# A change to a kernel

A Trainium2 kernel in Tile. Each change is traced through the code before it is run; then its result is given, and at the end why.

## The inputs

The reference program's inputs, by name, type and shape:

~~~text
x: float32 [3125, 256]
src: int32 [50000]
dst: int32 [50000]
edge_attr_2: float32 [50000, 2]
L0_gnn_W_forward: float32 [64, 256]
L0_gnn_W_reverse: float32 [64, 256]
L0_gnn_attn_forward: float32 [1, 4, 64]
L0_mix_Wq: float32 [4, 256, 256]
L0_mix_Wk: float32 [4, 256, 256]
L0_mix_Wv: float32 [4, 256, 256]
L0_mix_Wo: float32 [4, 256, 256]
L0_mix_bo: float32 [4, 256]
L0_mix_ln1_g: float32 [4, 256]
L0_mix_ln1_b: float32 [4, 256]
L0_mix_W1: float32 [4, 256, 1024]
L0_mix_b1: float32 [4, 1024]
L0_mix_W2: float32 [4, 1024, 256]
L0_mix_b2: float32 [4, 256]
L0_mix_ln2_g: float32 [4, 256]
L0_mix_ln2_b: float32 [4, 256]
L0_ffn_gate_w: float32 [256, 8]
L0_ffn_gate_b: float32 [8]
L0_ffn_W1: float32 [8, 256, 512]
L0_ffn_b1: float32 [8, 512]
L0_ffn_W2: float32 [8, 512, 256]
L0_ffn_b2: float32 [8, 256]
L1_gnn_weight: float32 [512, 256]
L1_gnn_bias: float32 [256]
L1_mix_w_qkv: float32 [256, 768]
L1_mix_b_qkv: float32 [768]
L1_mix_kln_g: float32 [32]
L1_mix_kln_b: float32 [32]
L1_mix_vln_g: float32 [32]
L1_mix_vln_b: float32 [32]
L1_mix_w1: float32 [256, 256]
L1_mix_b1: float32 [256]
L1_mix_w2: float32 [256, 256]
L1_mix_b2: float32 [256]
L1_ffn_Wr: float32 [256, 8]
L1_ffn_br: float32 [8]
L1_ffn_W1: float32 [8, 256, 256]
L1_ffn_b1: float32 [8, 256]
L1_ffn_g1: float32 [8, 256]
L1_ffn_be1: float32 [8, 256]
L1_ffn_m1: float32 [8, 256]
L1_ffn_v1: float32 [8, 256]
L1_ffn_W2: float32 [8, 256, 256]
L1_ffn_b2: float32 [8, 256]
L1_ffn_g2: float32 [8, 256]
L1_ffn_be2: float32 [8, 256]
L1_ffn_m2: float32 [8, 256]
L1_ffn_v2: float32 [8, 256]
L1_ffn_Wo: float32 [8, 256, 256]
L1_ffn_bo: float32 [8, 256]
~~~

## The kernel

This version passes the check below. Parts that the changes do not touch are left out, as marked.

~~~python
from contextlib import ExitStack, contextmanager
import concourse.bass as bass
import concourse.tile as tile
from concourse import mybir
from concourse.masks import make_identity
from concourse._compat import with_exitstack
F32 = mybir.dt.float32
I32 = mybir.dt.int32
AF = mybir.ActivationFunctionType
ALU = mybir.AluOpType
AX = mybir.AxisListType
N, E, D = 3125, 50000, 256
P = 125
NT = N // P
# ... lines 15 to 17 left out
FF = 1024
NF = FF // 128
NE = 8
EH = 512
# ... lines 22 to 46 left out
def bc(ap, axis, n):
    a = ap.unsqueeze(axis)
    shape = list(a.shape)
    shape[axis] = n
    return a.to_broadcast(shape)
Q = 128
LAST = N - (NT - 1) * Q
NPAD = NT * Q
QB = 108
# ... lines 56 to 62 left out
ME = 256
HB = EH // 128
MT = (2 * N + NE * (ME - 1)) // ME
ST = -(-N // ME) * ME
# ... lines 67 to 117 left out
    X = pre.tile([Q, NT, D], F32, name="X", tag="X")
    nc.gpsimd.memset(X[:, NT - 1, :], 0.0)
    for t0, n in TG:
# ... lines 121 to 125 left out
def node_dma(eng, sb, dr, t0, n, store=False):
    m = n if t0 + n < NT else n - 1
    parts = []
    if m:
        parts.append((sb[:, 0:m, :], dr[t0 * Q:(t0 + m) * Q, :].rearrange("(t p) c -> p t c", p=Q)))
    if m < n:
        parts.append((sb[0:LAST, m, :], dr[(NT - 1) * Q:N, :]))
    for a, b in parts:
        if store:
            eng.dma_start(b, a)
        else:
            eng.dma_start(a, b)
@with_exitstack
def fast_path(ctx: ExitStack, tc: tile.TileContext, i, out, ident, flag, X):
    nc = tc.nc
    const = ctx.enter_context(tc.tile_pool(name="fconst", bufs=1))
    psum = ctx.enter_context(tc.tile_pool(name="fpsum", bufs=1, space=bass.MemoryType.PSUM))
    dram = ctx.enter_context(tc.tile_pool(name="fdram", bufs=1, space=bass.MemoryType.DRAM))
    stat = ctx.enter_context(tc.tile_pool(name="fstat", bufs=3))
    def ps(kind, shape):
        return psum.tile(shape, F32, name=kind, tag=kind, bufs=2)
    iota = const.tile([Q, Q], F32, name="iota", tag="iota")
    nc.gpsimd.iota(iota, pattern=[[1, Q]], base=0, channel_multiplier=0, allow_small_or_imprecise_dtypes=True)
# ... lines 149 to 151 left out
    earlier = const.tile([Q, Q], F32, name="earlier", tag="earlier")
    nc.gpsimd.memset(earlier, 1.0)
    nc.gpsimd.affine_select(out=earlier, in_=earlier, compare_op=ALU.is_gt, fill=0.0, base=0,
                            pattern=[[1, Q]], channel_multiplier=-1)
    below = const.tile([Q, NE, NE], F32, name="below", tag="below")
    nc.gpsimd.memset(below, 1.0)
    nc.gpsimd.affine_select(out=below, in_=below, compare_op=ALU.is_gt, fill=0.0, base=0,
                            pattern=[[1, NE], [-1, NE]], channel_multiplier=0)
# ... lines 160 to 165 left out
    src1 = const.tile([Q, NS], I32, name="src1", tag="src1")
    tq = const.tile([Q, QB], F32, name="tq", tag="tq")
# ... lines 168 to 174 left out
    def row_load(pool, name, a=0, n=None, **kw):
        lo, hi = _ROWS[name]
        lo += a
        n = hi - lo if n is None else n
        t = pool.tile([Q, n], F32, name=f"r_{name}", tag=f"r_{name}", **kw)
        nc.scalar.dma_start(t, i["rows"][:, lo:lo + n].to_broadcast([Q, n]))
        return t
    def rows(t):
        return LAST if t == NT - 1 else Q
    def width(t0, n):
        return (n - 1) * Q + rows(t0 + n - 1)
    def ln_stats(x, n):
        mv = stat.tile([Q, 5, 2], F32, name="mv", tag="mv")
        for t in range(n):
            st = stat.tile([Q, 6], F32, name="st", tag="st", bufs=4)
            nc.vector.bn_stats(st, x[:, t, :])
            nc.vector.bn_aggr(mv[:, t, :], st)
        rs = stat.tile([Q, 5], F32, name="rs", tag="rs")
        nc.scalar.activation(rs[:, 0:n], mv[:, 0:n, 1], AF.Sqrt, bias=eps5)
        nc.vector.reciprocal(rs[:, 0:n], rs[:, 0:n])
        return mv, rs
    def normed(dst, x, mv, rs, j):
        nc.vector.tensor_scalar(dst, x, mv[:, j, 0:1], rs[:, j:j + 1], op0=ALU.subtract, op1=ALU.mult)
# ... lines 198 to 205 left out
    def gather(dst, tab, idx, b):
        nc.gpsimd.indirect_dma_start(
            out=dst, out_offset=None, in_=tab[:, :],
            in_offset=bass.IndirectOffsetOnAxis(ap=idx[:, b:b + 1], axis=0))
    def one_hot(pool, b, n, tag="oh", bufs=2):
        oh = pool.tile([Q, 4, Q], F32, name="oh", tag=tag, bufs=bufs)
        nc.vector.tensor_tensor(oh[:, 0:n, :], bc(iota, 1, n), bc(tq[:, b:b + n], 2, Q), ALU.is_equal)
# ... lines 213 to 217 left out
    def queued():
        with ExitStack() as s:
            for eng in (nc.vector, nc.scalar, nc.tensor):
                last = next((x for x in reversed(nc.cur_bb.bb.instructions) if x.engine == eng.engine), None)
                if last is not None:
                    s.enter_context(tc.issue_after(last))
            yield
    def softmax_of(pool, lg):
        n = lg.shape[1]
        m = pool.tile([Q, n], F32, name="sm_m", tag="sm_m", bufs=2)
        nc.vector.tensor_reduce(m, lg, AX.X, ALU.max)
        nc.vector.tensor_tensor(lg, lg, bc(m, 2, NE), ALU.subtract)
        nc.scalar.activation(lg, lg, AF.Exp)
        s = pool.tile([Q, n], F32, name="sm_s", tag="sm_s", bufs=2)
        nc.vector.tensor_reduce(s, lg, AX.X, ALU.add)
# ... lines 233 to 235 left out
    def add_biases(pool, t0, n, cw, bt, tag="cwT", bufs=2):
# ... lines 237 to 246 left out
    def add_expert(py, cw, t):
        r = rows(t)
        nc.vector.scalar_tensor_tensor(X[0:r, t, :], py, cw, X[0:r, t, :], op0=ALU.mult, op1=ALU.add)
    slot = const.tile([Q, 2, NT], I32, name="slot", tag="slot")
    gate = const.tile([Q, 2, NT], F32, name="gate", tag="gate")
    used = const.tile([Q, NE], F32, name="used", tag="used")
    nc.gpsimd.iota(used, pattern=[[ST, NE]], base=0, channel_multiplier=0, allow_small_or_imprecise_dtypes=True)
# ... lines 254 to 261 stand in the diff
    g0tab = dram.tile([NPAD, C4], F32, name="g0tab", tag="g0tab")
    with ExitStack() as l0:
        wp = l0.enter_context(tc.tile_pool(name="w0", bufs=1))
        g0 = l0.enter_context(tc.tile_pool(name="g0", bufs=1))
        rowQ = g0.tile([Q, PB], I32, name="rowQ", tag="rowQ")
        cnt = g0.tile([Q, QB], F32, name="cnt", tag="cnt")
        mv1, rs1, mv2, rs2 = (g0.tile([Q, NT] + ([2] if k % 2 == 0 else []), F32, name=f"ln{k}", tag=f"ln{k}")
                              for k in range(4))
        nc.vector.memset(mv1, 0.0)
        table = dram.tile([NPAD, 136], F32, name="table", tag="table")
# ... lines 272 to 278 stand in the diff
        RC = 3
        RQ, RP = RC * CH // 4, RC * CH // 8
        FIRST, DONE = 0.0733, 0.81
        held = {}
        def read_edges(g, part):
            if g * RC >= NCH:
                return
            if part == 0:
                es = g0.tile([Q, RP, 24], F32, name="es", tag="es", bufs=3)
                srcI = g0.tile([Q, 4 * RQ], I32, name="srcI", tag="srcI", bufs=3)
                nil = g0.tile([Q, 4 * RQ], F32, name="nil", tag="nil", bufs=3)
# ... lines 290 to 293 left out
            at = g0.tile([Q, n], I32, name="at", tag="at", bufs=2)
# ... lines 295 to 297 left out
        def sort_edges(g):
            if g * RC >= NCH:
                return
            es, srcI, nil, _ = held[g * RC]
            a = g * RQ
            n = bc(cnt[:, a:a + RQ:2], 2, 12)
            sh = g0.tile([Q, 2, RP, 12], F32, name="sh", tag="vs", bufs=2)
            for k in range(1, 4):
                nc.vector.scalar_tensor_tensor(sh[:, min(k, 2) - 1], n, float(k), es[:, :, 3 * k:3 * k + 12],
                                               op0=ALU.is_equal, op1=ALU.mult)
                if k > 1:
                    nc.vector.tensor_tensor(sh[:, 0], sh[:, 0], sh[:, 1], ALU.add)
            nc.vector.scalar_tensor_tensor(es[:, :, 12:24], n, 4.0, es[:, :, 12:24], op0=ALU.is_ge, op1=ALU.mult)
# ... lines 311 to 313 left out
            own = g0.tile([Q, RQ, 4], F32, name="own", tag="own")
            nc.vector.tensor_tensor(own, bc(cnt[:, a:a + RQ], 2, 4), bc(iota[:, 0:4], 1, RQ), ALU.is_gt)
            own = own.rearrange("p b j -> p (b j)")
            nc.vector.tensor_scalar(nil, own, -1.0, 1e30, op0=ALU.add, op1=ALU.mult)
            nc.vector.scalar_tensor_tensor(own, src, -float(NPAD), own, op0=ALU.add, op1=ALU.mult)
            nc.vector.tensor_scalar(src1[:, 4 * a:4 * (a + RQ)], own, float(NPAD), None, op0=ALU.add)
        def quads_of_edges():
            def tmp(name, shape, dt=F32, tag="", p=Q):
                many = {"gt": 4, "acc0": 4, "oh": 2, "vs": 2}.get(tag, 1)
                return g0.tile([p] + shape, dt, name=name, tag=tag, bufs=many)
            P1 = Q - 3
            W = E // P1
            bI = tmp("bI", [RB], I32, tag="m0", p=1)
            nc.scalar.dma_start(bI, i["dst"].rearrange("(o b j) -> o b j", o=1, j=RE)[:, :, 0])
            dI = tmp("dI", [W + 1], I32, tag="gt", p=P1)
            nc.gpsimd.memset(dI[:, W:W + 1], NPAD)
# ... lines 330 to 332 left out
            sI = tmp("sI", [W], I32, tag="gt", p=P1)
# ... lines 334 to 340 left out
            for k in range(8):
                a = k * SEGM
                if k:
                    nc.gpsimd.dma_start(etab[a:a + 3 * W - 3 * k].rearrange("(p j) -> p j", p=1), ef[0:1, 3 * k:3 * W])
                    a += 3 * W - 3 * k
                q = 1 if k else 0
                nc.gpsimd.dma_start(etab[a:a + 3 * W * (P1 - q)].rearrange("(p j) -> p j", j=3 * W), ef[q:P1, :])
# ... lines 348 to 354 stand in the diff
            pb = ps("seg", [Q, RB])
            nc.tensor.matmul(pb, ones[0:1, :], bF, start=True, stop=True)
            bB = tmp("bB", [RB], tag="m0")
            nc.vector.tensor_copy(bB, pb)
            dF = tmp("dF", [W + 1], tag="gt", p=P1)
            nc.vector.tensor_copy(dF, dI)
            up = tmp("up", [W], tag="gt", p=P1)
            nc.vector.tensor_tensor(up, dF[:, 1:W + 1], dF[:, 0:W], ALU.is_ge)
            nc.vector.tensor_reduce(oks[0:P1, 1:2], up, AX.X, ALU.min)
            nid = tmp("nid", [NT], tag="h1")
            nc.gpsimd.iota(nid, pattern=[[Q, NT]], base=0, channel_multiplier=1, allow_small_or_imprecise_dtypes=True)
            nidI = tmp("nidI", [NT], I32, tag="h11")
            nc.gpsimd.iota(nidI, pattern=[[Q, NT]], base=0, channel_multiplier=1)
            lim = tmp("lim", [2, NT], tag="h2")
            for q, (a, z) in enumerate(SEEK):
                nc.gpsimd.memset(lim[:, 0, q:q + 1], float(a))
                nc.gpsimd.memset(lim[:, 1, q:q + 1], float(z - 1 if z < RB else z))
# ... lines 372 to 378 left out
            nc.vector.tensor_reduce(nb[:, 1:NT], low, AX.X, ALU.add)
            nc.vector.tensor_reduce(nb[:, 0:1], low0, AX.X, ALU.add)
# ... lines 381 to 383 left out
            nc.vector.tensor_tensor(good, nb, lim[:, 0, :], ALU.is_ge)
            nc.vector.tensor_tensor(lim[:, 1, :], nb, lim[:, 1, :], ALU.is_le)
            nc.vector.tensor_tensor(good, good, lim[:, 1, :], ALU.mult)
            nc.vector.tensor_reduce(oks[:, 0:1], good, AX.X, ALU.min)
            nc.vector.tensor_scalar(nb, nb, -1.0, 0.0, op0=ALU.add, op1=ALU.max)
            nbI = tmp("nbI", [NT], I32, tag="h5")
            drow = i["dst"].rearrange("(b j) -> b j", j=RE)
            got = []
            for k, (a, z) in enumerate(((0, 13), (13, 19), (19, NT))):
# ... lines 393 to 395 left out
                g = tmp("got", [z - a, RE], I32, tag="gt" if k else "vals0")
# ... lines 397 to 401 left out
            nc.gpsimd.memset(EC[:, NT:NT + 1], float(E))
            for a, g in got:
                z = a + g.shape[1]
                nc.vector.tensor_tensor(g, g, bc(nidI[:, a:z], 2, RE), ALU.is_lt)
                nc.vector.tensor_reduce(EC[:, a:z], g, AX.X, ALU.add)
            nc.vector.scalar_tensor_tensor(EC[:, 0:NT], nb, float(RE), EC[:, 0:NT], op0=ALU.mult, op1=ALU.add)
# ... lines 408 to 421 left out
            nc.vector.tensor_tensor(deg, mk[:, :, 3], EC[:, 0:NT], ALU.subtract)
# ... lines 423 to 425 left out
            nqI = tmp("nqI", [NT], I32, tag="h5")
# ... lines 427 to 437 left out
            nc.vector.tensor_scalar(oks[:, 2:3], tot[:, NT:NT + 1], float(QB * Q), None, op0=ALU.is_le)
            has = tmp("has", [NT], tag="h10")
            nc.vector.tensor_scalar(nid, nid, float(QB * Q), None, op0=ALU.add)
            nc.vector.tensor_scalar(has, nq, 0.5, None, op0=ALU.is_gt)
            to = tmp("to", [NT], tag="h2")
# ... lines 443 to 446 left out
            toI = tmp("toI", [NT], I32, tag="h5")
            for q in range(NT):
# ... lines 449 to 453 left out
                put = nc.gpsimd.indirect_dma_start(
# ... lines 455 to 489 left out
            eI = tmp("eI", [2, PB], I32, tag="acc0")
# ... lines 491 to 495 left out
            nc.vector.scalar_tensor_tensor(eF[:, 0, :], eF[:, 1, :], float(SEG), eF[:, 0, :], op0=ALU.mult, op1=ALU.add)
            nc.vector.tensor_copy(rowQ, eF[:, 0, :])
            tI = tmp("tI", [2, PB], I32, tag="acc0")
# ... lines 499 to 506 left out
            for w, (a, z, lo, hi) in enumerate(WINS):
                nc.gpsimd.memset(bk[:, 0, a // 2:z // 2 + 1], float(lo * Q))
                nc.gpsimd.memset(bk[:, 1, a // 2:z // 2 + 1], float((hi + 1) * Q))
# ... lines 510 to 512 left out
            nc.vector.tensor_tensor(chk[:, 0, :], ends[:, 0, :], bk[:, 0, :], ALU.is_ge)
            nc.vector.tensor_tensor(chk[:, 1, :], ends[:, 1, :], bk[:, 1, :], ALU.is_lt)
            nc.vector.tensor_reduce(oks[:, 3:4], chk.rearrange("p a b -> p (a b)"), AX.X, ALU.min)
            nc.vector.tensor_tensor(ends, ends, bc(bk[:, 0, :], 1, 2), ALU.subtract)
            le = tmp("le", [len(WINS), 2], tag="gt")
            for w0, w1, n in _runs([(z - a + 1) // 2 for a, z, _, _ in WINS]):
                a, z = WINS[w0][0] // 2, WINS[w1 - 1][1] // 2 + 1
                nc.vector.tensor_copy(le[:, w0:w1, 0], ends[:, 0, a:z:n])
                nc.vector.tensor_copy(le[:, w0:w1, 1], ends[:, 1, a + n - 1:z:n])
            wide = tmp("wide", [len(WINS)], tag="h2")
            nc.vector.tensor_tensor(wide, le[:, :, 1], le[:, :, 0], ALU.subtract)
            nc.vector.tensor_scalar(wide, wide, float(Q - 1), None, op0=ALU.is_le)
            nc.vector.tensor_reduce(oks[:, 4:5], wide, AX.X, ALU.min)
            rc = tmp("rc", [NC], tag="h5")
            nc.gpsimd.iota(rc, pattern=[[Q, NC]], base=0, channel_multiplier=1, allow_small_or_imprecise_dtypes=True)
            for k in range(NC):
                nc.vector.tensor_scalar(wide, le[:, :, 0], rc[:, k:k + 1], None, op0=ALU.is_le)
                nc.vector.scalar_tensor_tensor(mask[:, k, :], le[:, :, 1], rc[:, k:k + 1], wide, op0=ALU.is_ge,
                                               op1=ALU.mult)
            ok = tmp("ok", [1], tag="h6")
            nc.vector.tensor_reduce(ok, oks, AX.X, ALU.min)
# ... lines 534 to 536 left out
            nc.vector.tensor_reduce(ok1, pt, AX.X, ALU.min)
# ... lines 538 to 540 left out
        with ExitStack() as s:
            tmp = s.enter_context(tc.tile_pool(name="t0", bufs=1))
# ... lines 543 to 555 left out
            for t0, n in TG:
                mv, rs = ln_stats(X[:, t0:t0 + n, :], n)
                v = mv1[:, t0:t0 + n, 1]
                nc.vector.tensor_tensor(v, mv[:, 0:n, 1], rs[:, 0:n], ALU.mult)
                nc.vector.tensor_tensor(v, v, rs[:, 0:n], ALU.mult)
                tb = tmp.tile([Q, 5, 136], F32, name="tb", tag="tb", bufs=2)
                for j in range(n):
                    x = X[:, t0 + j, :]
                    normed(x, x, mv, rs, j)
# ... lines 565 to 567 left out
                    pm = ps("mm", [Q, 136])
                    product(pm, [xt[:, k, :] for k in range(KC)],
                            [wcat[:, k].rearrange("p a b -> p (a b)") for k in range(KC)])
                    nc.scalar.copy(tb[:, j, :], pm)
                nc.sync.dma_start(table[t0 * Q:(t0 + n) * Q, :].rearrange("(t p) c -> p t c", p=Q), tb[:, 0:n, :])
# ... lines 573 to 585 stand in the diff
            n, k = CH, 8
            q0, q1 = b0 // 4, b1 // 4
            es, _, nil, first = held[c]
            e3 = es.rearrange("p b (j f) -> p (b j) f", f=3)
            m = m2[c % 2]
            for h0 in range(b0, b1, 8):
                gt = gts.pop(h0)
                nc.vector.tensor_tensor(gt[:, 0:k].rearrange("p j (s c) -> p j s c", s=2),
                                        gt[:, 0:k].rearrange("p j (s c) -> p j s c", s=2),
                                        bc(e3[:, h0 - first:h0 - first + k, 1:3], 3, 68), ALU.mult)
# ... lines 596 to 599 left out
            nc.vector.tensor_tensor(sc, sc, bc(nil[:, b0 - first:b1 - first], 2, 4), ALU.add)
            cm = g0.tile([Q, 4], F32, name="cm", tag="cm", bufs=2)
            nc.vector.tensor_reduce(cm, sc.rearrange("p j h -> p h j"), AX.X, ALU.max)
# ... lines 603 to 605 left out
            m4 = g0.tile([4, 1], F32, name="m4", tag="m4", bufs=2)
            nc.vector.tensor_reduce(m4, pt, AX.X, ALU.max)
            dg = g0.tile([4, 4], F32, name="dg", tag="dg", bufs=2)
# ... lines 609 to 613 left out
            if c:
                nc.vector.tensor_tensor(Mall[:, c, :], pb, Mall[:, c - 1, :], ALU.max)
                R = g0.tile([Q, 4], F32, name="R", tag="R", bufs=2)
                nc.vector.tensor_tensor(R, Mall[:, c - 1, :], Mall[:, c, :], ALU.subtract)
# ... lines 618 to 620 left out
            w = g0.tile([Q, CH, 4], F32, name="w", tag="w", bufs=2)
            nc.vector.tensor_tensor(w[:, 0:n], sc, bc(Mall[:, c, :], 1, n), ALU.subtract)
            nc.scalar.activation(w[:, 0:n], w[:, 0:n], AF.Exp)
            yield
            oh = one_hot(g0, q0, q1 - q0)
            for h0 in range(b0, b1, 8):
                v = g0.tile([Q, 8, C4], F32, name="vals", tag="vals0")
# ... lines 628 to 633 left out
                vs = g0.tile([Q, 2, C4], F32, name="vs", tag="vs", bufs=2)
                nc.vector.tensor_tensor(vs, v4[:, :, 0, :], v4[:, :, 1, :], ALU.add)
                yield
                for b in range(h0 // 4, h0 // 4 + 2):
# ... lines 638 to 643 left out
                    if b == z:
                        to_buckets(w_, open_seg.pop(w_), c, R, z == WINS[w_][1])
                yield
        def to_buckets(w, sg, c, R, ends):
            for q, mask in shares(w):
                if q not in open_acc:
                    open_acc[q] = (g0.tile([Q, C4], F32, name="acc0", tag="acc0", bufs=4), c)
                    ac = open_acc[q][0]
                    if mask is None:
# ... lines 653 to 655 left out
                else:
# ... lines 657 to 661 left out
                    if mask is None:
# ... lines 663 to 665 left out
                if ends and w == OF_BUCKET[q][-1]:
                    nc.sync.dma_start(g0tab[q * Q:(q + 1) * Q, :], open_acc.pop(q)[0])
# ... lines 668 to 670 left out
        def fetch(c, half):
            if c < NCH:
                h0 = c * CH + 8 * half
                gt = g0.tile([Q, 8, 136], F32, name="gt", tag="gt", bufs=4)
                _, srcI, _, first = held[c]
# ... lines 676 to 698 left out
        def mixer():
            deviations(mv1, rs1, 0, NT)
            begun = None
            for l in range(L):
# ... lines 703 to 707 left out
                w1 = wp.tile([Q, KC, FF], F32, name="w1", tag="w1")
                nc.sync.dma_start(w1, i["W1"][l].rearrange("(k p) c -> p k c", p=Q))
                w2 = wp.tile([Q, NF, D], F32, name="w2", tag="w2")
                nc.sync.dma_start(w2, i["W2"][l].rearrange("(k p) c -> p k c", p=Q))
                bo = row_load(wp, "bo", l * D, D)
                b2 = row_load(wp, "b2", l * D, D)
# ... lines 714 to 878 left out
        class Keys:
# ... lines 880 to 884 left out
            def rows(self, z):
                for t in range(self.done, min(z, NT)):
                    while self.normal < min(t + 3, NT):
                        normal(self.hn[:, self.normal, 0:D], self.normal, mv1, rs1)
                        self.normal += 1
                    pt = transposed(self.hn[:, t, 0:D])
                    for k in range(KC):
                        nc.scalar.activation(hT[:, k, t, :], pt[:, k, :], AF.Identity,
                                             bias=col("ln1_b", self.l * KC + k), scale=col("ln1_g", self.l * KC + k))
                    self.done = t + 1
        class Forward:
            def __init__(self, l, chunks, w1, w2, b2):
                self.l, self.chunks, self.b2 = l, chunks, b2
            def rows(self, c, j):
                t, l = self.chunks[c][0] + j, self.l
                h = work.tile([Q, D], F32, name="h2", tag="h", bufs=3)
                normal(h, t, mv2, rs2)
                pt = transposed(h)
                for k in range(KC):
                    nc.scalar.activation(hT[:, k, t, :], pt[:, k, :], AF.Identity,
                                         bias=col("ln2_b", l * KC + k), scale=col("ln2_g", l * KC + k))
                nc.vector.tensor_tensor(X[:, t, :], X[:, t, :], self.b2, ALU.add)
        def edges():
# ... lines 908 to 917 left out
            for k in range(2):
                m2.append(g0.tile([Q, CH, 69], F32, name=f"m{k}", tag=f"m{k}"))
# ... lines 920 to 929 left out
            for c in range(NCH):
                for j, _ in enumerate(chunk(c)):
# ... lines 932 to 940 left out
        wt = g0.tile([Q, KC, NE], F32, name="wt", tag="wt")
        nc.sync.dma_start(wt, i["gate_w"].rearrange("(k p) e -> p k e", p=Q))
        gb = row_load(g0, "gate_b")
        FA = g0.tile([Q, NCH, 4], F32, name="FA", tag="FA")
        def end_of_edges():
            for _ in todo:
                pass
            nc.vector.tensor_tensor(FA, Mall, bc(Mall[:, NCH - 1, :], 1, NCH), ALU.subtract)
            nc.scalar.activation(FA, FA, AF.Exp)
        def fold(t0, n):
            xs = X[:, t0:t0 + n, :]
            x0 = g0.tile([Q, 4, D], F32, name="x0", tag="gt", bufs=4)
            if t0 + n == NT:
                nc.vector.memset(x0[:, n - 1, :], 0.0)
            node_dma(nc.sync, x0[:, 0:n, :], i["x"], t0, n)
            ac = g0.tile([Q, 4, C4], F32, name="ac", tag="gt", bufs=4)
# ... lines 957 to 959 left out
            nc.vector.tensor_tensor(xs, xs, x0[:, 0:n, :], ALU.add)
            a4 = ac[:, 0:n, :].rearrange("p j (h f) -> p j h f", f=65)
            F = g0.tile([Q, 4, 4], F32, name="F", tag="F", bufs=2)
            for j in range(n):
                nc.vector.tensor_copy(F[:, j, :], FA[:, closed[t0 + j], :])
            den = g0.tile([Q, 4, 4], F32, name="den", tag="den", bufs=2)[:, 0:n]
# ... lines 966 to 970 left out
            x4 = xs.rearrange("p j (h f) -> p j h f", f=64)
            nc.vector.tensor_tensor(x4, x4, a4[:, :, :, 0:64], ALU.add)
            yield
        def dispatch(t0, n):
# ... lines 975 to 984 stand in the diff
                hx = work.tile([Q, KC, Q], F32, name="hx", tag="qT")
                nc.scalar.copy(hx, pt)
                yield
                product(pg[:, j, :], [hx[:, k, :] for k in range(KC)], [wt[:, k, :] for k in range(KC)])
            def small(name):
                return g0.tile([Q, 4, NE], F32, name=name, tag=name, bufs=2)[:, 0:n, :]
            lg = small("lg")
            nc.vector.tensor_tensor(lg, pg, bc(gb, 1, n), ALU.add)
            ov = g0.tile([Q, 2, 4, NE, NE], F32, name="over", tag="gt", bufs=4)
            over, more = ov[:, 0, 0:n], ov[:, 1, 0:n]
            nc.vector.tensor_tensor(over, bc(lg, 2, NE), bc(lg, 3, NE), ALU.is_equal)
# ... lines 996 to 1000 left out
            nc.vector.tensor_reduce(took, over, AX.X, ALU.add)
            nc.vector.tensor_scalar(took, took, 1.5, None, op0=ALU.is_lt)
            yield
            if t0 + n == NT:
                nc.gpsimd.affine_select(out=took[:, n - 1, :], in_=took[:, n - 1, :], compare_op=ALU.is_gt, fill=0.0,
                                        base=LAST, pattern=[[0, NE]], channel_multiplier=-1)
# ... lines 1007 to 1015 left out
            sf = slotF[:, :, t0:t0 + n]
            sel = small("sel")
            nc.vector.scalar_tensor_tensor(sel, took, -BIG, at, op0=ALU.mult, op1=ALU.add)
            nc.vector.tensor_reduce(sf[:, 0, :], sel, AX.X, ALU.min)
            nc.vector.tensor_scalar(sf[:, 0, :], sf[:, 0, :], BIG, None, op0=ALU.add)
# ... lines 1021 to 1026 stand in the diff
                    put = nc.gpsimd.indirect_dma_start(
                        out=tok[:, :], out_offset=bass.IndirectOffsetOnAxis(ap=slot[0:r, k, t0 + j:t0 + j + 1], axis=0),
                        in_=hd[0:r, j, :], in_offset=None)
                    tc.add_to_no_dep_group("tok", put.ins)
                    tc.declare_no_dep(put.ins, group="tok", reason="no two tokens have the same row of an expert")
            yield
            softmax_of(g0, lg)
            cw = small("cw")
            nc.vector.tensor_tensor(cw, took, lg, ALU.mult)
            for k in range(2):
                nc.vector.tensor_tensor(sel, at, bc(sf[:, k, :], 2, NE), ALU.is_equal)
                nc.vector.tensor_tensor(sel, sel, cw, ALU.mult)
                nc.vector.tensor_reduce(gate[:, k, t0:t0 + n], sel, AX.X, ALU.add)
            yield
        done, due, todo, late, cleared = 0.0, 0.0, edges(), [], 0
        for step in mixer():
# ... lines 1043 to 1046 left out
            if late:
                for _ in range(2 if len(late) > 1 else 1):
                    with queued():
                        if late and next(late[0], 0) == 0:
                            late.pop(0)
            while due is not None and done >= due:
                with queued():
                    due = next(todo, (0, None))[1]
        for rest in late:
            for _ in rest:
# ... lines 1057 to 1065 left out
    def layer1_weights():
# ... lines 1067 to 1083 left out
        for k in range(KC + 1):
            v = (w["qkv"][:, k, D:3 * D] if k < KC else w["kvb"]).rearrange("p (h d) -> p h d", d=DH)
            nc.vector.tensor_reduce(hm[:, k, :], v, AX.X, ALU.add)
            nc.vector.tensor_scalar(hm[:, k, :], hm[:, k, :], 1.0 / DH, None, op0=ALU.mult)
            nc.vector.tensor_tensor(v, v, bc(hm[:, k, :], 2, DH), ALU.subtract)
# ... lines 1089 to 1097 left out
        for s, row in enumerate((lng, lnb)):
            nc.vector.tensor_copy(four[:, s, :].rearrange("p (h d) -> p h d", d=DH), bc(row[:, 1, :], 1, Q // DH))
# ... lines 1100 to 1104 left out
        for s in range(2):
# ... lines 1106 to 1108 left out
            nc.vector.tensor_scalar(w["cf"][:, 2 * s + 1, :], w["cf"][:, 2 * s, :], vc[:, 1:2], float((1, N)[s]),
# ... lines 1110 to 1113 left out
    with ExitStack() as l0e:
        ew = l0e.enter_context(tc.tile_pool(name="ew", bufs=2))
        SPE = mybir.EngineType.SP
        MR = MT - NE
        exI = ew.tile([Q, MR], I32, name="exI", tag="exI", bufs=1)
# ... lines 1119 to 1124 stand in the diff
                return ew.tile([Q] + shape, dt, name=name, tag=name, bufs=1)
            tiles, ti = tmp("tiles", [NE]), tmp("ti", [NE], I32)
            nc.vector.tensor_tensor(tiles, used, first, ALU.subtract)
            nc.vector.tensor_scalar(tiles, tiles, float(ME - 1), None, op0=ALU.add)
            nc.vector.tensor_copy(ti, tiles)
# ... lines 1130 to 1137 left out
            nth, eidx = iota[:, 0:MR], iota[:, 0:NE]
            eoh = tmp("eoh", [MR, NE])
            nc.vector.tensor_tensor(eoh, bc(upto, 1, MR), bc(nth, 2, NE), ALU.is_le)
            ex = tmp("ex", [MR])
            nc.vector.tensor_reduce(ex, eoh, AX.X, ALU.add)
            nc.vector.tensor_scalar(ex, ex, float(NE - 1), None, op0=ALU.min)
            nc.vector.tensor_copy(exI, ex)
            nc.vector.tensor_tensor(eoh, bc(eidx, 1, MR), bc(ex, 2, NE), ALU.is_equal)
            nc.vector.tensor_tensor(tiles, upto, tiles, ALU.subtract)
            start = tmp("start", [NE])
# ... lines 1148 to 1154 stand in the diff
            nc.vector.tensor_copy(rowI, row)
# ... lines 1156 to 1179 stand in the diff
                v1, v2, v3, rr = i["e_W1"][k:k + 1, :, :], i["e_W2"][k:k + 1, :, :], i["e_b2"][k:k + 1, :], k * ST
                src = tok[rr:rr + ME, :]
            else:
                re = nc.values_load(exI[0:1, k - NE:k - NE + 1], engines=(SPE,), min_val=0, max_val=NE - 1)
# ... lines 1184 to 1190 stand in the diff
            w2 = ew.tile([Q, HB, D], F32, name="ew2", tag="ew2", bufs=3)
            nc.sync.dma_start(w2, v2.rearrange("o (k p) c -> p (o k) c", p=Q))
            b2 = ew.tile([Q, D], F32, name="eb2", tag="eb2", bufs=3)
            nc.sync.dma_start(b2, v3.to_broadcast([Q, D]))
            return w1, w2, hr, b2
        def turned(hr):
            pt = ps("tr", [Q, KC, 2, Q])
            for j in range(2):
                for c in range(KC):
                    nc.tensor.transpose(pt[:, c, j, :], hr[:, j, c * Q:(c + 1) * Q], ident)
            hT = ew.tile([Q, KC, ME], F32, name="hTe", tag="hTe")
            nc.vector.tensor_copy(hT, pt.rearrange("p c j q -> p c (j q)"))
            return hT
        table = table_of_tiles()
        def tiles_of_experts(k0, k1):
            nonlocal l1w
# ... lines 1207 to 1213 stand in the diff
                    product(pm, [w1[:, c, f * 128:(f + 1) * 128] for c in range(KC)], [hT[:, c, :] for c in range(KC)])
                    nc.scalar.activation(gT[:, f, :], pm, AF.Gelu,
                                         bias=be[:, f, k:k + 1] if k < NE else b1[:, k - NE, f:f + 1])
                if k + 1 < k1:
                    hT = turned(loaded[k + 1][2])
                py = ps("acc", [Q, 2, D])
                for j in range(2):
                    product(py[:, j, :], [gT[:, f, j * Q:(j + 1) * Q] for f in range(HB)],
# ... lines 1222 to 1228 stand in the diff
                    continue
                next(table, None)
                if k >= 9 and k % 3 == 0:
                    l1w = next(ready, l1w)
# ... lines 1233 to 1236 left out
        OFTEN = MT - 4
        tiles_of_experts(0, OFTEN)
        rest = nc.values_load(restI[0:1, 0:1], min_val=0, max_val=MR)
        with tc.If(rest > OFTEN - NE):
            tiles_of_experts(OFTEN, MT)
# ... lines 1242 to 1247 left out
    def norms_of_experts():
        for s in ("1", "2"):
# ... lines 1250 to 1254 left out
            nc.vector.tensor_tensor(b, cols_of("f_b" + s), cols_of("f_m" + s), ALU.subtract)
# ... lines 1256 to 1263 left out
    for k in range(4):
        nc.vector.memset(kvs[k][:, :, Q:Q + 1], 1.0)
    yes, yts = {}, {}
    def fetch_y(g):
# ... lines 1268 to 1279 stand in the diff
        r = rows(t)
        for k in range(2):
            nc.vector.scalar_tensor_tensor(X[0:r, t, :], yes[g][0:r, 2 * (t - t0) + k, :], gate[0:r, k, t:t + 1],
                                           X[0:r, t, :], op0=ALU.mult, op1=ALU.add)
        st = stat.tile([Q, 6], F32, name="st", tag="st", bufs=4)
# ... lines 1285 to 1299 left out
    def product_y(t):
        t0, n = ENT[ENT_OF[t]]
        if t == t0:
            yts[t0] = c4("yt").rearrange("p a (b c) -> p (a b) c", c=D)
        py = ps("seg", [Q, D])
        product(py, [xT[:, k, t, :] for k in range(KC)], [l1w["g"][:, KC + k, :] for k in range(KC)])
        nc.scalar.copy(yts[t0][:, t - t0, :], py)
        if t == t0 + n - 1:
            nc.sync.dma_start(xtab[t0 * Q:(t0 + n) * Q, :].rearrange("(t p) c -> p t c", p=Q), yts.pop(t0)[:, 0:n, :])
    def keys_values():
        cx = [ps("acc", [Q, Q + 1]) for _ in range(2)]
        ks = ps("seg", [Q, 2, Q + 1])
        def sums(t):
            kv, r = kvs[t % 4], rows(t)
# ... lines 1314 to 1318 left out
        for t in range(NT + 3):
            if t < NT:
# ... lines 1321 to 1327 left out
                nc.vector.tensor_reduce(va, sq, AX.X, ALU.add)
# ... lines 1329 to 1369 left out
        for _ in kvsteps:
# ... lines 1371 to 1406 left out
    def route(ts):
        t0, n = ts[-1], len(ts)
        xs = X[:, t0:t0 + n, :]
        mv, rs = ln_stats(xs, n)
# ... lines 1411 to 1426 left out
        for _ in add_biases(wk, t0, n, rw, l1w["fbo"], tag="c4", bufs=7):
# ... lines 1428 to 1472 left out
        py = ps("acc", [Q, D])
        product(py, [xT[:, k, q, :] for k in range(KC)], [l1w["g"][:, k, :] for k in range(KC)])
        o = wk.tile([Q, D], F32, name="o", tag="h", bufs=2)
        nc.scalar.activation(o, ac, AF.Copy, scale=rdeg[:, q:q + 1])
# ... lines 1477 to 1548 left out
def general_path(ctx: ExitStack, tc: tile.TileContext, i, out, x0):
    nc = tc.nc
    const = ctx.enter_context(tc.tile_pool(name="const", bufs=1))
    psum = ctx.enter_context(tc.tile_pool(name="psum", bufs=1, space=bass.MemoryType.PSUM))
    dram = ctx.enter_context(tc.tile_pool(name="dram", bufs=1, space=bass.MemoryType.DRAM))
    def ps(kind, shape):
        bufs = {"tr": 2, "mm": 2, "acc": 2, "eq": 1, "seg": 1}[kind]
# ... lines 1556 to 1559 left out
    before = const.tile([P, P], F32, name="before", tag="before")
    nc.gpsimd.memset(before, 1.0)
    nc.gpsimd.affine_select(out=before, in_=before, compare_op=ALU.is_gt, fill=0.0, base=0,
                            pattern=[[-1, P]], channel_multiplier=1)
    below = const.tile([P, NE, NE], F32, name="below", tag="below")
    nc.gpsimd.memset(below, 1.0)
    nc.gpsimd.affine_select(out=below, in_=below, compare_op=ALU.is_gt, fill=0.0, base=0,
                            pattern=[[1, NE], [-1, NE]], channel_multiplier=0)
    spare = const.tile([P, 1], F32, name="spare", tag="spare")
    nc.gpsimd.iota(spare, pattern=[[0, 1]], base=N, channel_multiplier=1,
                   allow_small_or_imprecise_dtypes=True)
# ... lines 1571 to 1576 left out
    zero = const.tile([P, C0], F32, name="zero", tag="zero")
# ... lines 1578 to 1602 left out
    stat = ctx.enter_context(tc.tile_pool(name="stat", bufs=2))
    def ln_stats(x):
        mv = stat.tile([P, NT, 2], F32, name="mv", tag="mv")
# ... lines 1606 to 1611 left out
        rs = stat.tile([P, NT], F32, name="rs", tag="rs")
        nc.vector.reciprocal(rs, sd)
        return mv, rs
    def normed(dst, x, t, mv, rs):
        nc.vector.tensor_scalar(dst, x[:, t, :], mv[:, t, 0:1], rs[:, t:t + 1],
                                op0=ALU.subtract, op1=ALU.mult)
# ... lines 1618 to 1650 left out
    def gather(dst, tab, tile_no):
        nc.gpsimd.indirect_dma_start(
            out=dst, out_offset=None, in_=tab[:, :],
            in_offset=bass.IndirectOffsetOnAxis(ap=src[:, tile_no:tile_no + 1], axis=0))
    def nodes(ap):
        return ap.rearrange("(p t) c -> p t c", t=NT)
    with ExitStack() as l0:
        X = x0[0:P]
        nc.sync.dma_start(X, nodes(i["x"]))
        edge = l0.enter_context(tc.tile_pool(name="edge", bufs=1))
# ... lines 1661 to 1666 left out
        mv, rs = ln_stats(X)
# ... lines 1668 to 1671 left out
        wp = l0.enter_context(tc.tile_pool(name="w0", bufs=1))
# ... lines 1673 to 1683 left out
        for t0 in range(0, NT, 5):
# ... lines 1685 to 1721 left out
        H = 4
        for i0 in range(0, ET, H):
# ... lines 1724 to 1736 left out
            off = edge.tile([P, H], F32, name="off", tag="off", bufs=2)
# ... lines 1738 to 1746 left out
        for l in range(L):
# ... lines 1748 to 1752 left out
            w1 = wp.tile([128, KC, FF], F32, name="w1", tag="w1")
            nc.sync.dma_start(w1, i["W1"][l].rearrange("(k p) c -> p k c", p=128))
            w2 = wp.tile([128, NF, D], F32, name="w2", tag="w2")
            nc.sync.dma_start(w2, i["W2"][l].rearrange("(k p) c -> p k c", p=128))
            bo = row_load(wp, "bo", l * D, D)
            b2 = row_load(wp, "b2", l * D, D)
            mv, rs = ln_stats(X)
# ... lines 1760 to 1836 left out
            mv, rs = ln_stats(X)
# ... lines 1838 to 1860 left out
    X = x0[0:P]
    nc.sync.dma_start(X, nodes(i["x"]))
    with ExitStack() as l0f:
        fold = l0f.enter_context(tc.tile_pool(name="fold", bufs=2))
        for t0 in range(0, NT, 5):
            xs = X[:, t0:t0 + 5, :]
# ... lines 1867 to 1886 left out
    def normed_T(pool, x):
        xT = pool.tile([128, KC, NT, P], F32, name="xT", tag="xT")
        mv, rs = ln_stats(x)
# ... lines 1890 to 1908 left out
        for t0, n in CHUNKS:
# ... lines 1910 to 1921 left out
    with ExitStack() as l0e:
        ep = l0e.enter_context(tc.tile_pool(name="ep", bufs=1))
        ew = l0e.enter_context(tc.tile_pool(name="ew", bufs=2))
        xT = normed_T(ep, X)
        pr = router(ep, xT, "gate_w", "gate_b")
        over = ep.tile([P, NT, NE, NE], F32, name="over", tag="over")
# ... lines 1928 to 1937 left out
        NB = EH // 128
        for e in range(NE):
            w1 = ew.tile([128, KC, EH], F32, name="ew1", tag="ew1")
            nc.sync.dma_start(w1, i["e_W1"][e].rearrange("(k p) c -> p k c", p=128))
            w2 = ew.tile([128, NB, D], F32, name="ew2", tag="ew2")
# ... lines 1943 to 1954 left out
    with ExitStack() as l1:
        lp = l1.enter_context(tc.tile_pool(name="lp", bufs=1))
        work = l1.enter_context(tc.tile_pool(name="work1", bufs=2))
        edge = l1.enter_context(tc.tile_pool(name="edge1", bufs=1))
        xn = lp.tile([P, NT, D], F32, name="xn", tag="xn")
        xT = lp.tile([128, KC, NT, P], F32, name="xnT", tag="xnT")
        xtab = dram.tile([N, D], F32, name="xtab", tag="xtab")
        mv, rs = ln_stats(X)
        for t0 in range(0, NT, 5):
# ... lines 1964 to 1969 left out
        H = 4
# ... lines 1971 to 1982 left out
        w1 = weights("m_w1", D)
        w2 = weights("m_w2", D)
# ... lines 1985 to 2020 left out
        for t0, n in CHUNKS:
# ... lines 2022 to 2044 left out
        for t0 in range(0, NT, 5):
# ... lines 2046 to 2073 left out
    with ExitStack() as l1e:
        ep = l1e.enter_context(tc.tile_pool(name="ep1", bufs=1))
        ew = l1e.enter_context(tc.tile_pool(name="ew1", bufs=2))
# ... lines 2077 to 2115 left out
def kernel(**inputs):
# ... lines 2117 to 2134 left out
    rows = {
# ... lines 2136 to 2166 left out
~~~

## The check

Each version is built for the chip and then run in the instruction-level simulator with its race detector on. The run must end, and the outputs must be finite and agree with the reference within bounds. A version can fail by a data race, a semaphore race, a deadlock, NaN or inf, wrong values, a read of memory that it has not written, or a refusal by the build. The simulator fills memory that was never written with NaN and refuses most reads of bytes that still belong to an earlier tile. Tile gives a tile its slot at its first write; tiles of one tag take their slots in the order in which the code first writes them, while other ready work may be reordered; a deadlock over slots is found when the kernel is built.

## Change 1, to the kernel above

~~~diff
--- before.py
+++ after.py
@@ -254,8 +254,8 @@
     first = const.tile([Q, NE], F32, name="first", tag="first")
     nc.gpsimd.iota(first, pattern=[[ST, NE]], base=0, channel_multiplier=0, allow_small_or_imprecise_dtypes=True)
     slotF = const.tile([Q, 2, NT], F32, name="slotF", tag="slotF")
-    tok = dram.tile([NE * ST, D], F32, name="tok", tag="tok")
-    yex = dram.tile([MT * ME, D], F32, name="yex", tag="yex")
+    tok = dram.tile([NE * ST, D + 2], F32, name="tok", tag="tok")
+    y2 = dram.tile([3 * NPAD + ME, D], F32, name="y2", tag="y2")
     Mall = const.tile([Q, NCH, 4], F32, name="Mall", tag="Mall")
     closed = {}
     xtab = dram.tile([NPAD + 1, D], F32, name="xtab", tag="xtab")
@@ -272,7 +272,7 @@
         SEGM = 24 * SEG
         etab = dram.tile([8 * SEGM], F32, name="etab", tag="etab")
         marks = dram.tile([QB * Q + NPAD, 4], F32, name="marks", tag="marks")
-        zero = g0.tile([Q, Q], F32, name="zero", tag="zero")
+        zero = g0.tile([Q, Q + 1], F32, name="zero", tag="zero")
         nc.vector.memset(zero, 0.0)
         oks = const.tile([Q, 8], F32, name="oks", tag="oks")
         nc.vector.memset(oks, 1.0)
@@ -348,7 +348,7 @@
                 a += 3 * W * (P1 - q)
                 nc.gpsimd.dma_start(etab[a:(k + 1) * SEGM].rearrange("(p j) -> p j", p=1), zero[0:1, 0:(k + 1) * SEGM - a])
             nc.gpsimd.dma_start(marks[0:QB * Q, :].rearrange("(p a r) c -> p a (r c)", p=QB, a=4),
-                                bc(zero[0:QB, :], 1, 4))
+                                bc(zero[0:QB, 0:Q], 1, 4))
             yield
             bF = tmp("bF", [RB], tag="vs", p=1)
             nc.vector.tensor_copy(bF, bI)
@@ -573,13 +573,11 @@
         def clear(e):
             with queued():
                 nc.vector.memset(zero, 0.0)
-            nc.sync.dma_start(tok[e * ST:(e + 1) * ST, :].rearrange("(p r) (h c) -> p (r h) c", p=Q, h=2),
-                              bc(zero, 1, 2 * ST // Q))
+            n = ST // Q * (D + 2) // (Q + 1)
+            nc.sync.dma_start(tok[e * ST:(e + 1) * ST, :].rearrange("(p r) c -> p (r c)", p=Q)
+                              .rearrange("p (n c) -> p n c", n=n), bc(zero, 1, n))
             if e == NE - 1:
-                nc.sync.dma_start(xtab[NPAD:NPAD + 1, :].rearrange("o (h c) -> o h c", h=2), bc(zero[0:1, :], 1, 2))
-                a = (MT - 4) * ME
-                nc.sync.dma_start(yex[a:MT * ME, :].rearrange("(p r) (h c) -> p (r h) c", p=Q, h=2),
-                                  bc(zero, 1, 8 * ME // Q))
+                nc.sync.dma_start(xtab[NPAD:NPAD + 1, :].rearrange("o (h c) -> o h c", h=2), bc(zero[0:1, 0:Q], 1, 2))
         m2 = []
         def chunk(c):
             b0, b1 = c * CH, (c + 1) * CH
@@ -975,10 +973,12 @@
             xs = X[:, t0:t0 + n, :]
             mv, rs = ln_stats(xs, n)
             yield
-            hd = g0.tile([Q, 4, D], F32, name="hd", tag=f"m{t0 // 4 % 2}")
+            hd = g0.tile([Q, 4, D + 2], F32, name="hd", tag=f"m{t0 // 4 % 2}")
+            nc.gpsimd.iota(hd[:, 0:n, D], pattern=[[Q, n]], base=t0 * Q + 1, channel_multiplier=1,
+                           allow_small_or_imprecise_dtypes=True)
             pg = ps("seg", [Q, n, NE])
             for j in range(n):
-                normed(hd[:, j, :], xs[:, j, :], mv, rs, j)
+                normed(hd[:, j, 0:D], xs[:, j, :], mv, rs, j)
             yield
             for j in range(n):
                 pt = transposed(hd[:, j, :])
@@ -1021,6 +1021,7 @@
             nc.vector.tensor_tensor(sel, took, at, ALU.mult)
             nc.vector.tensor_reduce(sf[:, 1, :], sel, AX.X, ALU.max)
             nc.vector.tensor_copy(slot[:, :, t0:t0 + n], sf)
+            nc.vector.tensor_copy(hd[:, 0:n, D + 1], sf[:, 0, :])
             for j in range(n):
                 r = rows(t0 + j)
                 for k in range(2):
@@ -1119,6 +1120,12 @@
         rowI = ew.tile([Q, MR], I32, name="rowI", tag="rowI", bufs=1)
         restI = ew.tile([Q, 1], I32, name="restI", tag="restI", bufs=1)
         b1 = ew.tile([Q, MR, HB], F32, name="b1", tag="b1", bufs=1)
+        rowF = ew.tile([Q, MR], F32, name="rowF", tag="rowF", bufs=1)
+        nth2 = ew.tile([Q, 2], F32, name="nth2", tag="nth2", bufs=1)
+        nc.gpsimd.iota(nth2, pattern=[[Q, 2]], base=0, channel_multiplier=1, allow_small_or_imprecise_dtypes=True)
+        none2 = ew.tile([Q, 2], F32, name="none2", tag="none2", bufs=1)
+        nc.gpsimd.iota(none2, pattern=[[Q, 2]], base=2 * NPAD + 1, channel_multiplier=1,
+                       allow_small_or_imprecise_dtypes=True)
         be = cols_of("e_b1").rearrange("p (e f) -> p f e", f=HB)
         def table_of_tiles():
             def tmp(name, shape, dt=F32):
@@ -1148,7 +1155,7 @@
             nc.vector.scalar_tensor_tensor(start, tiles, -float(ME), first, op0=ALU.mult, op1=ALU.add)
             pick = tmp("pick", [MR, NE])
             nc.vector.tensor_tensor(pick, eoh, bc(start, 1, MR), ALU.mult)
-            row = tmp("row", [MR])
+            row = rowF
             nc.vector.tensor_reduce(row, pick, AX.X, ALU.add)
             nc.vector.scalar_tensor_tensor(row, nth, float(ME), row, op0=ALU.mult, op1=ALU.add)
             nc.vector.tensor_scalar(row, row, float(ME), float(NE * ST - ME), op0=ALU.add, op1=ALU.min)
@@ -1156,24 +1163,6 @@
             for f in range(HB):
                 nc.vector.tensor_tensor(pick, eoh, bc(be[:, f, :], 1, MR), ALU.mult)
                 nc.vector.tensor_reduce(b1[:, :, f], pick, AX.X, ALU.add)
-            yield
-            thr, off = tmp("thr", [NE, 2]), tmp("off", [NE, 2])
-            nc.vector.tensor_copy(thr[:, :, 0], first)
-            nc.vector.tensor_scalar(thr[:, :, 1], first, float(ME), None, op0=ALU.add)
-            nc.vector.scalar_tensor_tensor(off[:, :, 0], eidx, -float(ME), first, op0=ALU.mult, op1=ALU.add)
-            nc.vector.tensor_scalar(off[:, :, 1], start, float(ME - NE * ME), None, op0=ALU.add)
-            inc = tmp("inc", [2 * NE])
-            off = off.rearrange("p e s -> p (e s)")
-            nc.vector.tensor_copy(inc, off)
-            nc.vector.tensor_tensor(inc[:, 1:2 * NE], off[:, 1:2 * NE], off[:, 0:2 * NE - 1], ALU.subtract)
-            sp = tmp("sp", [2 * NT, 2 * NE])
-            sl = slotF.rearrange("p k t -> p (k t)")
-            nc.vector.tensor_tensor(sp, bc(sl, 2, 2 * NE), bc(thr.rearrange("p e s -> p (e s)"), 1, 2 * NT), ALU.is_ge)
-            nc.vector.tensor_tensor(sp, sp, bc(inc, 1, 2 * NT), ALU.mult)
-            back = tmp("back", [2 * NT])
-            nc.vector.tensor_reduce(back, sp, AX.X, ALU.add)
-            nc.vector.tensor_tensor(back, sl, back, ALU.subtract)
-            nc.vector.tensor_copy(slot.rearrange("p k t -> p (k t)"), back)
             yield
         def load(k):
             if k < NE:
@@ -1184,7 +1173,7 @@
                 rr = nc.values_load(rowI[0:1, k - NE:k - NE + 1], engines=(SPE,), min_val=0, max_val=NE * ST - ME)
                 v1, v2, v3 = (i[n][bass.ds(re, 1)] for n in ("e_W1", "e_W2", "e_b2"))
                 src = tok[bass.ds(rr, ME), :]
-            hr = ew.tile([Q, 2, D], F32, name="hr", tag="hr", bufs=3)
+            hr = ew.tile([Q, 2, D + 2], F32, name="hr", tag="hr", bufs=3)
             nc.sync.dma_start(hr, src.rearrange("(j p) c -> p j c", p=Q))
             w1 = ew.tile([Q, KC, EH], F32, name="ew1", tag="ew1", bufs=3)
             nc.sync.dma_start(w1, v1.rearrange("o (k p) c -> p (o k) c", p=Q))
@@ -1207,7 +1196,14 @@
             loaded = {k: load(k) for k in range(k0, min(k0 + 3, k1))}
             hT = turned(loaded[k0][2])
             for k in range(k0, k1):
-                w1, w2, _, b2 = loaded.pop(k)
+                w1, w2, hr, b2 = loaded.pop(k)
+                to, toI = (ew.tile([Q, 2, 2] if dt is F32 else [Q, 2], dt, name=f"to{dt is I32}", tag=f"to{dt is I32}",
+                                   bufs=3) for dt in (F32, I32))
+                base = float(k * ST) if k < NE else rowF[:, k - NE:k - NE + 1]
+                nc.vector.scalar_tensor_tensor(to[:, 0], hr[:, :, D + 1], base, nth2, op0=ALU.subtract, op1=ALU.is_equal)
+                nc.vector.scalar_tensor_tensor(to[:, 0], to[:, 0], -float(NPAD), hr[:, :, D], op0=ALU.mult, op1=ALU.add)
+                nc.vector.scalar_tensor_tensor(to[:, 1], hr[:, :, D], 0.0, none2, op0=ALU.is_equal, op1=ALU.mult)
+                nc.vector.scalar_tensor_tensor(toI, to[:, 0], float(NPAD - 1), to[:, 1], op0=ALU.add, op1=ALU.add)
                 gT = ew.tile([Q, HB, ME], F32, name="egT", tag="egT")
                 for f in range(HB):
                     pm = ps("mm", [Q, ME])
@@ -1222,7 +1218,12 @@
                             [w2[:, f, :] for f in range(HB)])
                 yo = ew.tile([Q, 2, D], F32, name="yo", tag="yo", bufs=3)
                 nc.vector.tensor_tensor(yo, py, bc(b2, 1, 2), ALU.add)
-                nc.scalar.dma_start(yex[k * ME:(k + 1) * ME, :].rearrange("(j p) c -> p j c", p=Q), yo)
+                for j in range(2):
+                    put = nc.gpsimd.indirect_dma_start(
+                        out=y2[:, :], out_offset=bass.IndirectOffsetOnAxis(ap=toI[:, j:j + 1], axis=0),
+                        in_=yo[:, j, :], in_offset=None)
+                    tc.add_to_no_dep_group("y2", put.ins)
+                    tc.declare_no_dep(put.ins, group="y2", reason="no two rows go to the same row")
                 if k + 3 < k1:
                     loaded[k + 3] = load(k + 3)
                 if k0:
@@ -1268,12 +1269,8 @@
         if g < len(ENT):
             t0, n = ENT[g]
             yes[g] = wk.tile([Q, 8, D], F32, name="ye", tag="gt1", bufs=3)
-            for j in range(n):
-                r = rows(t0 + j)
-                for k in range(2):
-                    nc.gpsimd.indirect_dma_start(
-                        out=yes[g][0:r, 2 * j + k, :], out_offset=None, in_=yex[:, :],
-                        in_offset=bass.IndirectOffsetOnAxis(ap=slot[0:r, k, t0 + j:t0 + j + 1], axis=0))
+            for k in range(2):
+                node_dma(nc.sync, yes[g][:, k:2 * n:2, :], y2[k * NPAD:(k + 1) * NPAD, :], t0, n)
     def add_y(t):
         g = ENT_OF[t]
         t0, n = ENT[g]
~~~

### Trace

1. Hunks in order.
- H1: `tok` rows widen to `D + 2` = 258; `yex` is replaced by DRAM `y2` of `3 * NPAD + ME` = 9856 rows.
- H2: `zero` becomes [128, 129].
- H3: the `marks` clear reads `zero[0:QB, 0:Q]`.
- H4: `clear(e)` re-tiles the `tok` clear in runs of 129; the `xtab` clear reads `zero[0:1, 0:Q]`; the `yex` tail clear goes.
- H5: `hd` (tags `m0`/`m1`) widens to 258; a GpSimd iota writes column 256; `normed` writes `0:D`; `transposed(hd[:, j, :])` is unchanged.
- H6: column 257 of `hd` gets `sf[:, 0, :]`.
- H7: new `rowF`, `nth2`, `none2` in `ew`.
- H8: `row` is `rowF`.
- H9: the slot remap block and one `yield` leave `table_of_tiles`.
- H10: `hr` widens to 258.
- H11: new tiles `to`, `toI`; four VectorE ops form destination rows.
- H12: the store of `yo` becomes two indirect scatters into `y2`, group "y2".
- H13: `fetch_y` loads `y2` by `node_dma`.

2. Constants: NT = 25, NPAD = 3200, LAST = 53, ST = 13·256 = 3328, MT = (6250 + 2040) // 256 = 32, MR = 24, OFTEN = 28.

3. H2 to H4. n = 26 · 258 // 129 = 52, and 52 · 129 = 6708 = 26 · 258 exactly. Destination [128, 52, 129] equals `bc(zero, 1, 52)`. `nc.vector.memset(zero, 0.0)` covers all 129 columns. The `marks` source is [108, 4, 128] against 13824 / 432 = 32 rows · 4 = 128. The `xtab` source is [1, 2, 128] against 256 columns. Shapes agree, and unused `tok` rows hold 0 in columns 256 and 257.

4. H5 space. `hd` is 4 · 258 · 4 = 4128 bytes; the same tags hold `[Q, CH, 69]`, and `fetch(c, half)` with 8 rows a half points to CH = 16, 4416 bytes. The tag does not grow.

5. H5 operand. Does `transposed` accept a [128, 258] operand? Its body is left out. The printed uses read `pt[:, k, :]` for k in `range(KC)` and copy `pt` into `hx` of [Q, KC, Q], so the result is two blocks of 128 columns; whether the body slices by KC or derives the count from the shape cannot be read. This stays open as a build risk.

6. H5, H6 writers of `hd`. Iota (GpSimd, SBUF, legal) writes `hd[p, j, 256]` = (t0 + j)·128 + p + 1, the node number plus one. `normed` writes 0:256, the copy writes 257 before the scatter `in_=hd[0:r, j, :]` is traced. All 258 columns of rows j < n are written. The iota becomes the tile's first write; `hd` of group t0 + 8 reuses the slot after the scatters of t0 release it, and those scatters were traced earlier on GpSimd, so no cycle forms.

7. Value of `sf[:, 0]`: `sel` = at − BIG·took, min, plus BIG gives the smaller slot; `sf[:, 1]` is the max of took·at, the larger. `used` starts at e·ST, so slots are `tok` row numbers.

8. H11 by hand. `hr[p, j]` is `tok` row base + j·128 + p by `"(j p) c -> p j c"`; `nth2` = p + 128j. First op: (col257 − base) == nth2 is 1 where this row is the token's first slot. Second: −3200·flag + (node + 1). Third: (col256 == 0)·`none2`, with `none2` = 6401 + p + 128j. Fourth: sum plus 3199.
- First slot: node, 0..3124.
- Second slot: 3200 + node.
- Empty row, flag 0: 3199 + 6401 + idx = 9600 + idx, at most 9855 < 9856.
- Empty row, flag 1 needs base + idx = 0, `tok` row 0, only if expert 0 has no token: 6400, in bounds and never read.
All values are integers below 2^24, so the I32 output is exact.

9. `base` for k ≥ 8 is the pointer scalar `rowF[:, k-8]`, SBUF fp32 on partition 0, like both inputs. Is `rowF` written before it is read? `load(k + 3)` at k = 5 already reads `rowI` for tile 8, which is copied from `row` after its last write, so `rowF` is traced before k = 8 and the read is ordered by Tile. `rowF` lives in `ew`, so it persists into the `tc.If`.

10. Tags. `dt is I32` yields "toFalse" and "toTrue", three slots each; `mybir.dt` members compare by identity. Each tile is released by ops of its own trip. `hr` now lives until the four ops of trip k, traced before `load(k + 3)` takes that slot: order holds with three slots. Growth in `ew` is some 300 bytes.

11. H9. Removing a `yield` only ends the generator earlier; `next(table, None)` tolerates that. `slot` is no longer rewritten and its last reader, the `yex` gather, is gone too.

12. Are the `y2` rows read by `fetch_y` all written? `node_dma` reads rows t0·128.. of each half, and only 53 rows of the last tile, so rows 0..3124 and 3200..6324. Every token has two taken experts (`took` is rank < 1.5 with ties broken), so two `tok` rows; each is loaded by tile e or by an overflow tile. If `rest` ≤ 20 the skipped tiles hold no needed rows. Each read row is written. The stepped destination `yes[g][:, k:2*n:2, :]` gives index 2j + k, as `add_y` reads it, and `gate[:, k]` matches `sf[:, k]`. `add_y` reads only `0:r` of `yes[g]`.

13. Are the scatters' destinations disjoint? Within one DMA indices are unique: tokens differ by node and flag, empty rows by idx. Across DMAs, empty rows collide: tile k, half j, partition p writes row 9600 + 128j + p whenever that `tok` row is empty. Tiles cover at least 28 · 256 = 7168 rows for 6250 tokens, so at least 918 empty-row writes fall on 256 rows. Collisions are certain: the last tile of each expert ends in empty rows, all reaching 9855 unless the count fills the tile. Spare tiles past the needed count (`ex` clamped to 7) load empty rows of expert 7 or the clamped row `NE * ST - ME`, and each writes 9600..9855 in full.

14. What orders those writes? `tc.declare_no_dep(put.ins, group="y2", ...)` removes the write-after-write edges among all puts; its reason is untrue for the dump rows. The Trainium skill, "DMA: Bandwidth & Descriptors", states that DMAs on one queue are not ordered in their writes and only the completion semaphore orders them. The `yo` and `toI` slots (three each) make trip k + 3 wait on the puts of trip k, but trips k + 1 and k + 2 have no wait on them. Adjacent spare tiles, such as 26 and 27, or a spare tile following expert 7's partial tile, write the same DRAM rows with nothing between them. With about 781 tokens an expert, 4 tiles each would need 32 in all; counts at or under 768 need 3. Either way consecutive trips with empty tails are few tiles apart: partial tiles come every two or three trips (k and k + 2 for an expert with two overflow tiles), and spare tiles are adjacent. The `tok` group is different: its indices really are unique.

15. Weighing. Values and coverage of `y2` close (steps 8, 12), and the dump rows are never read, so outputs would be right. The build risk in `transposed` rests on an unseen line. The printed lines show overlapping DRAM writes to rows 9600..9855 whose ordering was declared away. How the detector treats declared no-dependency pairs of indirect DMAs is not printed, which leaves room for a pass. The forecast is a data race on the dump rows of `y2`.

Verdict before the run: it fails with a data race (chance of passing: 40 in 100).

### Result

The version failed with a data race.

~~~text
RaceCondition: Single-core race (core 0)
WRITE(y2_111) without proper synchronization with prior op WRITE(y2_111) that updates DMASW7_49 to 1328, but this WRITE only waited on DMASW7_49 >= 1312. Both are SDMA packets (numbered per (queue, engine) ring, over the whole run, in the order their producers registered them): prior is packet #663 on SWDGE queue 0 (qPoolDynamic) engine 0; current is packet #665 on SWDGE queue 0 (qPoolDynamic) engine 0: same ring (engine 0), but no packet from #663 up to (not including) #665 carries DMB or WB, and a bit on the later packet itself orders nothing before it. Remedy: DMB or WB on the earlier packe [cut]
Prior Instruction I-13192 :  PL DMACopy wait:S[DMASW7_49]>=1312 out=[dt.float32@y2_111_set:[[256, 9856], [1, 256]]] in=[dt.float32@yo_13185_set+256:[[512, 128], [1, 256]], dt.int32@toTrue_13147_set+1:[[2, 128], [1, 1]], R[Pool_last_index_13190]] queue=qPoolDynamic mode=Copy oob_is_err=True cce_op=AluOpType.bypass single_packet=False ant_dge_precooked=False  update:S[DMASW7_49]+=16
Current Instruction I-13235 :  PL DMACopy wait:S[DMASW1_49]>=1328 out=[dt.float32@y2_111_set:[[256, 9856], [1, 256]]] in=[dt.float32@yo_13228_set+256:[[512, 128], [1, 256]], dt.int32@toTrue_13197_set+1:[[2, 128], [1, 1]], R[Pool_last_index_13233]] queue=qPoolDynamic mode=Copy oob_is_err=True cce_op=AluOpType.bypass single_packet=False ant_dge_precooked=False  update:S[DMASW1_49]+=16
Current Instruction Traceback:
  File 
~~~

## Trying a fix

Steps 13 and 14 found it: packets #663 and #665 write `y2_111` from the `j = 1` halves (`+256`, `toTrue+1`) of two trips, I-13192 and I-13235. `none2` is the same every trip, so empty rows share destinations; each trip needs dump rows of its own. The remedy is cut.

~~~diff
--- before.py
+++ after.py
@@ -256,5 +256,5 @@
     slotF = const.tile([Q, 2, NT], F32, name="slotF", tag="slotF")
     tok = dram.tile([NE * ST, D + 2], F32, name="tok", tag="tok")
-    y2 = dram.tile([3 * NPAD + ME, D], F32, name="y2", tag="y2")
+    y2 = dram.tile([3 * NPAD + MT * ME, D], F32, name="y2", tag="y2")
     Mall = const.tile([Q, NCH, 4], F32, name="Mall", tag="Mall")
     closed = {}
@@ -1203,5 +1203,6 @@
                 nc.vector.scalar_tensor_tensor(to[:, 0], hr[:, :, D + 1], base, nth2, op0=ALU.subtract, op1=ALU.is_equal)
                 nc.vector.scalar_tensor_tensor(to[:, 0], to[:, 0], -float(NPAD), hr[:, :, D], op0=ALU.mult, op1=ALU.add)
-                nc.vector.scalar_tensor_tensor(to[:, 1], hr[:, :, D], 0.0, none2, op0=ALU.is_equal, op1=ALU.mult)
+                nc.vector.tensor_scalar(to[:, 1], none2, float(k * ME), None, op0=ALU.add)
+                nc.vector.scalar_tensor_tensor(to[:, 1], hr[:, :, D], 0.0, to[:, 1], op0=ALU.is_equal, op1=ALU.mult)
                 nc.vector.scalar_tensor_tensor(toI, to[:, 0], float(NPAD - 1), to[:, 1], op0=ALU.add, op1=ALU.add)
                 gT = ew.tile([Q, HB, ME], F32, name="egT", tag="egT")
~~~

Empty rows of trip k go to 9600 + 256k + idx, at most 17791 of 17792, so the `y2` group's reason holds for them and fp32 stays exact. No SBUF is added. Remaining risks: the readers' wait on every put of the group, in the `tc.If` too, and spare tiles clamped onto real rows, which needs over 3072 tokens in expert 7. Both look smaller than the fault cured. Chance of passing: 82 in 100.

The patched version passed the check.

The pass confirms that dump rows of their own per trip end the race; it was not run on a chip. The patch cures the fault with the declaration kept and no order added. It costs a larger `y2` and one VectorE operation a trip. "Empty rows of trip k" omits step 8's row 6400. Not mended, and not shown by the run to be reached: the `min` with `NE * ST - ME`, which can repeat real rows.

## Why change 1 failed

A declared independence takes the waits between the puts away, so the destinations have to differ between any two puts of the group that nothing else orders. The Trainium skill, "DMA: Bandwidth & Descriptors", names the completion semaphore as the order that an author has. Before the change each trip stored to `yex[k * ME:(k + 1) * ME, :]`, disjoint by k. By the code only the checker objects: `fetch_y` reads no row above 6324, so the contested rows reach no output.

The trace in hindsight. Steps 13 and 14 decided it. Step 10 is false in "Growth in `ew` is some 300 bytes": `row`, `thr`, `off`, `inc`, `sp` and `back` (3688 bytes) leave, far more than is added, so `ew` shrinks. Step 13 is false in "6250 tokens": there are 3125 tokens with two `tok` rows each, so 6250 rows, and its 918 empty rows stand.

The runs settle two doubts: `transposed` accepts 258 columns (step 5), and the detector checks puts declared independent (step 15). Steps 4 (CH = 16), 7 and 12 rested on left-out lines. Step 14's tiles 26 and 27 were a guess; the message names no trip.

To carry over. When an indirect scatter is declared free of dependencies, compute the destination index for padding and empty rows as well, and check that it differs across all trips that can be in flight together, not only within one DMA.
